# A change to a kernel

A Trainium2 kernel in raw Bass. Each change is traced through the code before it is run; then its result is given, and at the end why.

## The inputs

From the reference program:

~~~python
kernel_name = 'mk_recurrent_d2_jaxref_r8_8aaf3b'
~~~

The reference program's inputs, by name, type and shape:

~~~text
L0_attn_hidden: float32 [1, 2048, 128]
L0_attn_norm1_w: float32 [128]
L0_attn_norm2_w: float32 [128]
L0_attn_g_wq: float32 [128, 128]
L0_attn_g_kv_down: float32 [128, 32]
L0_attn_g_k_up: float32 [32, 32]
L0_attn_g_v_up: float32 [32, 32]
L0_attn_g_wo: float32 [128, 128]
L0_attn_l_wq: float32 [128, 128]
L0_attn_l_wk: float32 [128, 32]
L0_attn_l_wv: float32 [128, 32]
L0_attn_l_wo: float32 [128, 128]
L0_ffn_shared_up: float32 [1, 128, 512]
L0_ffn_shared_down: float32 [1, 512, 128]
L0_ffn_routed_up: float32 [8, 128, 512]
L0_ffn_routed_down: float32 [8, 512, 128]
L0_ffn_router_w: float32 [128, 8]
L1_attn_Uq: float32 [8, 16, 32]
L1_attn_Vq: float32 [8, 32, 16]
L1_attn_bq: float32 [8, 16]
L1_attn_Uk: float32 [8, 16, 32]
L1_attn_Vk: float32 [8, 32, 16]
L1_attn_bk: float32 [8, 16]
L1_attn_Uv: float32 [8, 16, 32]
L1_attn_Vv: float32 [8, 32, 16]
L1_attn_bv: float32 [8, 16]
L1_ffn_gate_w: float32 [8, 128]
L1_ffn_experts_gate_up: float32 [8, 352, 128]
L1_ffn_experts_down: float32 [8, 128, 176]
L1_ffn_shared_gate_w: float32 [352, 128]
L1_ffn_shared_up_w: float32 [352, 128]
L1_ffn_shared_down_w: float32 [128, 352]
L1_ffn_shared_expert_gate_w: float32 [1, 128]
~~~

## The kernel

This version passes the check below. Parts that the changes do not touch are left out, as marked.

~~~python
from contextlib import ExitStack
import concourse.bass as bass
from concourse import mybir
P = 128
T = 2048
GT = 512
TPG = GT // P
NG = T // GT
NT = T // P
HQ, HKV, HD = 16, 4, 8
HQK = HQ + HKV
H1, HD1 = 8, 16
WIN = 32
LW = P + WIN
NQK = HQK * HD
NQKV = NQK + HKV * HD
KS0 = 9 * HD
KS1 = 6 * HD1
KM1 = KS1 + 2
F0, FC0 = 512, 4
E0 = 8
I1, IC1 = 176, 88
E1 = 10
# ... lines 24 to 40 left out
class PrepSems:
    def __init__(self, sem, prefix):
        self.cen = sem(prefix + "_cen")
# ... lines 44 to 72 left out
        self.pTc = sem(prefix + "_pTc")
# ... lines 74 to 81 left out
class AttSems:
    def __init__(self, sem, prefix):
        self.vst = sem(prefix + "_vst")
        self.score = sem(prefix + "_score")
        self.prob = sem(prefix + "_prob")
        self.mask = sem(prefix + "_mask")
        self.pv = sem(prefix + "_pv")
# ... lines 89 to 92 left out
class MaxSems:
    def __init__(self, sem, prefix):
        self.mx = sem(prefix + "_mx")
        self.mxr = sem(prefix + "_mxr")
        self.mn = sem(prefix + "_mn")
        self.mnT = sem(prefix + "_mnT")
        self.mnTc = sem(prefix + "_mnTc")
        self.row = sem(prefix + "_row")
class MoeSems:
    def __init__(self, sem, prefix):
        self.up = sem(prefix + "_up")
        self.act = sem(prefix + "_act")
        self.hid = sem(prefix + "_hid")
        self.dn = sem(prefix + "_dn")
        self.acc = sem(prefix + "_acc")
# ... lines 108 to 112 left out
def build(nc, A):
    F32, BF = mybir.dt.float32, mybir.dt.bfloat16
    ALU, ACT, AX = mybir.AluOpType, mybir.ActivationFunctionType, mybir.AxisListType
    ds = bass.ds
    V, S_, PE_, G_ = nc.vector, nc.scalar, nc.tensor, nc.gpsimd
    ctx = ExitStack()
    with ctx:
        def sb(name, shape, dt=F32):
            return ctx.enter_context(nc.sbuf_tensor("sb_" + name, shape, dt))
        def sem(name):
            return ctx.enter_context(nc.semaphore(name))
        x_all = sb("x_all", [P, NT, P])
        xnT_all = sb("xnT_all", [P, T])
        s_all = sb("s_all", [P, NT, P])
        o_all = sb("o_all", [P, NT, P])
        acc = sb("acc", [P, NT, P])
        v_all = sb("v_all", [P, NT, 8, VW])
        stack = sb("stack", [P, HQK, T], BF)
        ring = sb("ring", [P, 4, 1024])
        gates = sb("gates", [P, NT, E1])
# ... lines 133 to 143 left out
        rw0 = sb("rw0", [P, E0])
        rw1 = sb("rw1", [P, E0 + 1])
# ... lines 146 to 149 left out
        vst = sb("vst", [P, 2, 4, 32])
        oT = sb("oT", [P, 2, GT])
# ... lines 152 to 154 left out
        aT_st = sb("aT_st", [P, GT])
        yT_st = sb("yT_st", [P, GT])
# ... lines 157 to 161 left out
        cen = rr[:, TPG * NQK:TPG * NQK + GT].rearrange("p (t n) -> p t n", t=TPG)
        res1 = rr[:, 0:TPG * 2 * P].rearrange("p (t n) -> p t n", t=TPG)
        st80 = sb("st80", [P, 3, TPG * HQK])
        parts = sb("parts", [P, TPG, 6, P], BF)
        parts0 = parts[:, :, :, :].rearrange("p t a n -> p t (a n)")[:, :, 0:3 * NQK]\
            .rearrange("p t (a n) -> p t a n", a=3)
        parts1 = parts[:, :, :, :].rearrange("p t (a q) n -> p t a (q n)", q=2)
        kparts = sb("kparts", [P, TPG, 3 * 32], BF)
        pT = sb("pT", [P, 6, GT], BF)
        rden = sb("rden", [P, TPG, 4])
        lg = sb("lg", [P, NT, E0 + 1])
# ... lines 173 to 179 stand in the diff
        zerob = sb("zerob", [P, GT], BF)
        ps = ctx.enter_context(nc.psum_tensor("ps", [P, 8, 512], F32))
        ps_bf = ps[:, :, :].rearrange("p b n -> p (b n)").bitcast(BF)
        scr = nc.dram_tensor("parts_dram", (3, NG, P, 6, GT), BF, kind="Internal").ap()
        q0s, k0s = stack[:, 0:HQ, :], stack[:, HQ:HQK, :]
        q1s, k1s = stack[:, 0:H1, :], stack[:, H1:2 * H1, :]
        lrV = ring[:, 0, 0:3 * 2 * P].rearrange("p (m c n) -> p m c n", m=3, c=2)
        lrU = ring[:, 1, 0:3 * 2 * P].rearrange("p (m c n) -> p m c n", m=3, c=2)
        s_const, s_x, s_identb = sem("s_const"), sem("s_x"), sem("s_identb")
        s_fold, s_foldc, s_vones = sem("s_fold"), sem("s_foldc"), sem("s_vones")
        SG = PrepSems(sem, "p")
        AG, AL, AB = AttSems(sem, "ag"), AttSems(sem, "al"), AttSems(sem, "ab")
        MX = MaxSems(sem, "mx")
        M0, M1 = MoeSems(sem, "m0"), MoeSems(sem, "m1")
        w0, w1 = [sem("w0_0"), sem("w0_1")], [sem("w1_0"), sem("w1_1")]
        s_stk1, s_zero = sem("s_stk1"), sem("s_zero")
        R0, R1 = RouteSems(sem, "r0"), RouteSems(sem, "r1")
        s_cleared, s_silu, s_prod, s_y, s_out = sem("s_cleared"), sem("s_silu"), sem("s_prod"), sem("s_y"), sem("s_out")
        block = ctx.enter_context(nc.Block())
        consts = [(ident[:, :], A.ident), (tri[:, :], A.tri),
                  (band[:, :], A.band), (cosT[:, :, :, :], A.cosT), (sinT[:, :, :, :], A.sinT),
                  (normw[:, :], A.normw), (kvdT[:, :], A.kvdT), (kvup[:, :], A.kvup),
                  (wqkv[:, 0, 0:P], A.g_wq), (wqkv[:, 1, :], A.l_wqkv), (wo[:, :, :], A.wo),
                  (rw0[:, :], A.router0), (rw1[:, :], A.router1), (lrV, A.lrV), (lrU, A.lrU),
                  (bias1[:, :], A.bias1)]
        ALL_CONST = 16 * len(consts)
        def grp(buf, it):
            return buf[:, ds(TPG * it, TPG), :]
        def cols(it):
            return ds(GT * it, GT)
        def dve_rstd(dve, link, src, stat, inv_n, eps, sq_done, var, std_done, n):
            dve.wait_ge(sq_done, n)
            link(V.tensor_reduce(stat[0], src, AX.X, ALU.add))
            V.tensor_scalar(stat[1], stat[0], inv_n, eps, ALU.mult, ALU.add).then_inc(var, 1)
# ... lines 214 to 219 left out
        def dve_layernorm(dve, S, link, n, src, copies, keep=None):
            last = V.tensor_reduce(st4[:, 0, :], src, AX.X, ALU.add)
            if keep is not None:
                last = V.tensor_copy(keep, src)
            link(last)
            link(V.tensor_scalar(st4[:, 1, :], st4[:, 0, :], -1.0 / P, None, ALU.mult))
            V.tensor_tensor(cen, src, over(st4[:, 1, :], P), ALU.add).then_inc(S.cen, 1)
# ... lines 227 to 229 left out
            V.tensor_tensor(xn_st[:, :, :], cen, over(st4[:, 0, :], P), ALU.mult).then_inc(S.xn, 1)
            dve.wait_ge(S.xn, n + 1)
        def act_layernorm(act, S, n):
            act.wait_ge(S.cen, n + 1)
            S_.activation(SQ_LN, cen, ACT.Square).then_inc(S.sq, 1)
            act.wait_ge(S.var, n + 1)
            S_.activation(st4[:, 2, :], st4[:, 1, :], ACT.Sqrt).then_inc(S.std, 1)
        def dve_rms(dve, S, link, n, src):
            dve_rstd(dve, link, SQ_LN, STAT4, 1.0 / P, RMS_EPS, S.sq2, S.var2, S.std2, n + 1)
            V.tensor_tensor(y_st, src, over(st4[:, 0, :], P), ALU.mult).then_inc(S.y, 1)
# ... lines 240 to 269 left out
        def dve_rope_split(dve, S, link, n, it, layer):
            dve.wait_ge(S.qkvc, 2 * n + 2)
            full = [P, TPG, HQK, HD]
            half = [P, TPG, HQK, HD // 2]
# ... lines 274 to 277 left out
            V.tensor_tensor(ro.rearrange("p t (h d) -> p t h d", d=HD), x, cs.broadcast_to(full),
                            ALU.mult).then_inc(S.dch, 1)
            V.tensor_tensor(w[:, :, :, 0:HD:2], x[:, :, :, 1:HD:2], sn[:, :, :, 0:HD:2].broadcast_to(half),
                            ALU.mult).then_inc(S.dch, 1)
# ... lines 282 to 284 left out
            V.tensor_tensor(ro, ro, rt, ALU.add).then_inc(S.ro, 1)
# ... lines 286 to 288 left out
            V.tensor_tensor(rt.rearrange("p t (h d) -> p (t h) d", d=HD),
                            ro.rearrange("p t (h d) -> p (t h) d", d=HD),
                            over(st80[:, 0, :], HD), ALU.mult).then_inc(S.rn, 1)
# ... lines 292 to 300 left out
        def act_rope_split(act, S, n):
# ... lines 302 to 312 left out
            S_.activation(pT[:, 0:3, :].rearrange("p a n -> p (a n)"), ps_bf[:, 6 * 1024:6 * 1024 + 3 * GT],
                          ACT.Copy).then_inc(S.pTc, 1)
            S_.activation(pT[0:96, 3, :], ps_bf[0:96, 6 * 1024 + 3 * GT:8 * 1024], ACT.Copy).then_inc(S.pTc, 1)
        def pe_parts0(pe, S, n):
            pe.wait_ge(S.kp, n + 1)
            wait_past(pe, S.pTc, 2 * n)
# ... lines 319 to 326 left out
        def sp_stack0(sp, S, n, it, layer, used, total):
            if used is not None:
                sp.wait_ge(used, total)
            sp.wait_ge(S.pTc, 2 * n + 2)
            sp.dma_start(scr[layer, ds(it, 1), :, 0:3, :].rearrange("o p a t -> p (o a) t"), pT[:, 0:3, :]).then_inc(S.scr, 16)
            sp.dma_start(scr[layer, ds(it, 1), 0:96, 3:4, :].rearrange("o p a t -> p (o a) t"), pT[0:96, 3:4, :]).then_inc(S.scr, 16)
            sp.wait_ge(S.scr, 32 * n + 32)
            for a in range(3):
                for b in range(3):
                    r = (3 * a + b) * HD
                    sp.dma_start(q0s[r:r + HD, :, cols(it)],
                                 scr[layer, ds(it, 1), :, a, :].rearrange("o (h d) t -> d (o h) t", d=HD)).then_inc(S.stk, 16)
                    sp.dma_start(k0s[r:r + HD, :, cols(it)],
                                 scr[layer, ds(it, 1), 32 * b:32 * b + 32, 3, :].rearrange("o (h d) t -> d (o h) t", d=HD)).then_inc(S.stk, 16)
# ... lines 341 to 347 left out
        def att0_score(pe, A_, n, g, kv, kb, q0, first):
            w = GT - q0
            for u in range(2):
                if not first:
                    pe.wait_ge(A_.prob, 2 * n + u - 1)
# ... lines 353 to 356 left out
                last.then_inc(A_.score, 1)
        def att0_pv(pe, A_, n, par, bank, q0, masked, first, last_set):
            w = GT - q0
            pe.wait_ge(A_.vst, n + 1)
            if masked is not None:
                pe.wait_ge(A_.mask, masked)
            else:
                pe.wait_ge(A_.prob, 2 * n + 2)
# ... lines 365 to 368 left out
            last.then_inc(A_.pv, 1)
# ... lines 370 to 380 left out
        def dve_out(dve, A_, c, bank, pv_done):
            dve.wait_ge(A_.pv, pv_done)
            if c >= 2:
                dve.wait_ge(A_.fin, c - 1)
            V.tensor_copy(oT[:, c % 2, :], ps[:, bank, :]).then_inc(A_.oT, 1)
        def dve_normalise(dve, A_, c, bank, g, col, hd):
            dve.wait_ge(A_.fin, c + 1)
            src = ps[:, bank, :].rearrange("p (t h d) -> p t h d", t=TPG, h=4)
            if c:
                dve.wait_ge(A_.o, c)
            V.reciprocal(rden[:, :, :], src[:, :, :, hd]).then_inc(A_.och, 1)
            dve.wait_ge(A_.och, c + 1)
            V.tensor_tensor(
                o_all[:, TPG * g:TPG * (g + 1), col:col + 4 * hd].rearrange("p t (h d) -> p t h d", h=4),
                src[:, :, :, 0:hd], rden[:, :, :].unsqueeze(3).broadcast_to([P, TPG, 4, hd]),
                ALU.mult).then_inc(A_.o, 1)
# ... lines 397 to 400 left out
        def act_oproj(act, S, n, it, done, last):
            act.wait_ge(done, last)
            wait_past(act, S.oT, n)
            S_.activation(xn_st[:, :, :], grp(o_all, it), ACT.Copy).then_inc(S.ost, 1)
# ... lines 405 to 415 left out
        def dve_oproj(dve, S, n, it):
            dve.wait_ge(S.op, n + 1)
            V.tensor_tensor(cen, ps[:, 4, :].rearrange("p (t n) -> p t n", t=TPG), grp(s_all, it),
                            ALU.add).then_inc(S.ores, 1)
        def loc_score(pe, t, kv, w, first):
            n = 4 * t + kv
            if not first:
                pe.wait_ge(AL.prob, n - 1)
# ... lines 424 to 427 left out
            last.then_inc(AL.score, 1)
        def loc_exp(act, t, kv, w, late):
            n = 4 * t + kv
            act.wait_ge(AL.score, n + 1)
            if late:
                act.wait_ge(AL.pv, n - 3)
            b = 2 * (kv % 2)
            S_.activation(ring[:, kv, 0:4 * w].rearrange("p (b q) -> p b q", b=2), ps[:, b:b + 2, 0:2 * w],
                          ACT.Exp, scale=float(HD) ** -0.5).then_inc(AL.prob, 1)
        def loc_mask(dve, t, kv, w):
            dve.wait_ge(AL.prob, 4 * t + kv + 1)
            d = ring[:, kv, 0:4 * w].rearrange("p (h q) -> p h q", h=4)
            V.tensor_tensor(d, d, band[:, 0:w].unsqueeze(1).broadcast_to([P, 4, w]), ALU.mult).then_inc(AL.mask, 1)
        def loc_pv(pe, t, par, kv, w, tile0):
            pe.wait_ge(AL.mask, 4 * t + kv + 1)
            if kv == 0:
                pe.wait_ge(AL.vst, t + 1)
# ... lines 445 to 455 left out
            last.then_inc(AL.pv, 1)
# ... lines 457 to 462 left out
        def loc_out(act, t, par):
            act.wait_ge(AL.pv, 4 * t + 4)
# ... lines 465 to 467 left out
        def loc_normalise(dve, t):
# ... lines 469 to 474 left out
            V.tensor_tensor(o_all[:, ds(t, 1), :].rearrange("p o (h d) -> p (o h) d", d=HD), src[:, :, 0:HD],
                            over(r, HD), ALU.mult).then_inc(AL.o, 1)
# ... lines 477 to 484 left out
        def route_dve(dve, R, sig):
# ... lines 486 to 489 left out
            V.nop().then_inc(R.ready, 1)
# ... lines 491 to 494 left out
            for t in range(NT):
                V.max(top[:, t, :], lg[:, t, 0:E0]).then_inc(R.ch, 1)
# ... lines 497 to 499 left out
            for t in range(NT):
                V.match_replace(pr[:, t, :], top[:, t, :], lg[:, t, 0:E0], 0.0).then_inc(R.ch, 1)
# ... lines 502 to 504 left out
            if sig:
                link(V.tensor_scalar(rs[:, 3, :], lg[:, :, E0], 1.0, None, ALU.add))
                link(V.reciprocal(gates[:, :, E0], rs[:, 3, :]))
                link(V.tensor_copy(gates[:, :, E0 + 1], gates[:, :, E0]))
            V.nop().then_inc(R.ready, 1)
        def route_act(act, R, sig):
            act.wait_ge(R.ready, 1)
            last = S_.activation(lg[:, :, 0:E0], lg[:, :, 0:E0], ACT.Exp)
            if sig:
                last = S_.activation(lg[:, :, E0], lg[:, :, E0], ACT.Exp, scale=-1.0)
            last.then_inc(R.ex, 1)
        def moe_down(pe, M, n, par, k, chunks, lhs, slot, first):
            pe.wait_ge(M.hid, 2 * n + 2)
            if not first:
                pe.wait_ge(M.acc, n - 1)
            for t in range(TPG):
                for c in range(chunks):
                    last = PE_.matmul(ps[:, 4 + par, t * P:(t + 1) * P], lhs(c, t),
                                      wdn[0:k, slot, c, :], start=(c == 0), stop=(c == chunks - 1),
                                      skip_group_check=True)
            last.then_inc(M.dn, 1)
        def moe_add(dve, M, n, par, g, gate, late):
            dve.wait_ge(M.dn, n + 1)
            if late:
                dve.wait_ge(M.acc, n)
            for t in range(TPG):
                a = acc[:, TPG * g + t, :]
                y = ps[:, 4 + par, t * P:(t + 1) * P]
                if gate is None:
                    last = V.tensor_tensor(a, y, a, ALU.add)
                else:
                    last = V.scalar_tensor_tensor(out=a, in0=y, scalar=gate(TPG * g + t), in1=a,
                                                  op0=ALU.mult, op1=ALU.add)
            last.then_inc(M.acc, 1)
        def hid0(par, c, lo, n):
            return ring[:, 2 * par + c // 2, (c % 2) * GT + lo:(c % 2) * GT + lo + n]
        def up0(pe, n, g, slot, first):
            for c in range(FC0):
                if c % 2 == 0 and not first:
                    pe.wait_ge(M0.hid, 2 * n - 1 + c // 2)
                last = PE_.matmul(ps[:, c, :], wup[:, slot, c * P:(c + 1) * P], xnT_all[:, g * GT:(g + 1) * GT],
                                  start=True, stop=True)
                if c % 2:
                    last.then_inc(M0.up, 1)
        def gelu0(act, n, par, late):
            for u in range(2):
                act.wait_ge(M0.up, 2 * n + u + 1)
                if u == 0 and late:
                    act.wait_ge(M0.dn, n - 1)
                S_.activation(ring[:, 2 * par + u, :], ps[:, 2 * u:2 * u + 2, :].rearrange("p b n -> p (b n)"),
# ... lines 555 to 561 stand in the diff
                if not first and c == 2:
                    pe.wait_ge(M1.hid, 2 * n)
                last = PE_.matmul(ps[0:IC1, c, :], wup[:, slot, c * IC1:(c + 1) * IC1],
# ... lines 565 to 570 stand in the diff
                act.wait_ge(M1.hid, 2 * n - 2)
            S_.activation(ring[0:IC1, 2 * par, :], ps[0:IC1, 0:2, :].rearrange("p b n -> p (b n)"),
                          ACT.Silu).then_inc(M1.act, 1)
        def mult1(dve, n, par, late):
            dve.wait_ge(M1.act, n + 1)
            dve.wait_ge(M1.up, 2 * n + 2)
            if late:
                dve.wait_ge(M1.dn, n - 1)
            V.tensor_tensor(ring[0:IC1, 2 * par + 1, :], ring[0:IC1, 2 * par, :],
                            ps[0:IC1, 2:4, :].rearrange("p b n -> p (b n)"), ALU.mult).then_inc(M1.hid, 2)
        def down1(pe, n, par, slot, first):
            moe_down(pe, M1, n, par, IC1, 2,
                     lambda c, t: ring[0:IC1, 2 * par + 1, c * GT + t * P:c * GT + (t + 1) * P], slot, first)
        NU1 = 2 * NG
        NKB = NT
# ... lines 586 to 611 stand in the diff
            V.tensor_copy(mparts[:, 0, :], mneg[:, 1, :]).then_inc(MX.mn, 1)
            dve.wait_ge(MX.mn, 4 * u + 3)
            V.tensor_tensor(mparts[:, 1, :], mneg[:, 1, :], mparts[:, 0, :], ALU.subtract).then_inc(MX.mn, 1)
        def max_tail_pe(pe, u, bank):
            pe.wait_ge(MX.mn, 4 * u + 4)
            PE_.transpose(ps_bf[0:32, bank * 1024:bank * 1024 + P], mparts[:, :, :].rearrange("p a m -> p (a m)"),
                          identb[:, :]).then_inc(MX.mnT, 1)
        def max_tail_act(act, u, bank):
            act.wait_ge(MX.mnT, u + 1)
            if u:
                act.wait_ge(MX.row, ROW * u)
            S_.activation(mT[:, :], ps_bf[0:32, bank * 1024:bank * 1024 + P], ACT.Copy).then_inc(MX.mnTc, 1)
        def max_tail_sp(sp, u):
            h0, q0 = where1(u)
            sp.wait_ge(MX.mnTc, u + 1)
            for a in range(2):
# ... lines 628 to 643 stand in the diff
                if late:
# ... lines 645 to 658 stand in the diff
                           skip_group_check=True)
        B1 = (1, 2, 3, 5)
        def act_layer1(act, S, it):
            n = NG + it
            act_oproj(act, S, n, it, AL.o, NT)
            act_layernorm(act, S, n)
            act.wait_ge(S.xnT, n + 1)
            S_.activation(aT_st[:, :], ps[:, 0, :], ACT.Copy).then_inc(S.xnTc, 1)
            act.wait_ge(S.xnTc, 2 * n + 1)
            S_.activation(xnT_all[:, cols(it)], aT_st[:, :], ACT.Copy).then_inc(S.xnTc, 1)
            act.wait_ge(S.lg, n + 1)
            S_.activation(lg[:, ds(TPG * it, TPG), :],
                          ps[:, 4, 0:TPG * (E0 + 1)].rearrange("p (t e) -> p t e", t=TPG), ACT.Copy).then_inc(S.lgc, 1)
            act.wait_ge(S.qkvc, 2 * (n + NG) + 2)
            S_.activation(v_all[:, ds(TPG * it, TPG), :, 0:HD1],
                          qkv_st[:, :, 2 * P:3 * P].rearrange("p t (h d) -> p t h d", d=HD1),
# ... lines 675 to 681 left out
            for half, bank in ((0, 6), (1, 0)):
                S_.activation(pT[:, 3 * half:3 * half + 3, :].rearrange("p a n -> p (a n)"),
                              ps_bf[:, bank * 1024:bank * 1024 + 3 * GT], ACT.Copy).then_inc(S.pTc, 1)
        def pe_layer1(pe, S, it):
            n = NG + it
            pe.wait_ge(S.pTc, 2 * (n + NG))
# ... lines 688 to 691 left out
            for t in range(TPG):
                last = PE_.matmul(ps[:, B1[t], 0:3 * P], aT_st[:, t * P:(t + 1) * P], wl1[:, :],
# ... lines 694 to 696 left out
            for t in range(TPG):
                last = PE_.matmul(ps[:, 4, t * (E0 + 1):(t + 1) * (E0 + 1)], aT_st[:, t * P:(t + 1) * P],
# ... lines 699 to 702 left out
            for half, bank in ((0, 6), (1, 0)):
                for a in range(3):
                    for t in range(TPG):
                        at = bank * 1024 + a * GT + t * P
                        last = PE_.transpose(ps_bf[:, at:at + P], parts1[:, t, a, half * P:(half + 1) * P],
# ... lines 708 to 710 left out
        def dve_layer1(dve, S, link, it):
# ... lines 712 to 714 left out
            link(V.tensor_tensor(cen, cen, grp(acc, it), ALU.mult))
            link(V.tensor_tensor(cen, grp(x_all, it), cen, ALU.add))
            dve_layernorm(dve, S, link, n, cen, NG, keep=grp(x_all, it))
# ... lines 718 to 720 left out
            for t in range(TPG):
                last = V.tensor_tensor(qkv_st[:, t, :], ps[:, B1[t], 0:3 * P], bias1[:, :], ALU.add)
# ... lines 723 to 730 left out
        def sp_tail(sp):
            with sp.Fori(0, NG) as it:
                sp_stack0(sp, SG, NG + it, it, 1, AG.pv, N_SETS)
            def load(w, slot, up_src, dn_src, k, c, n_up):
                sp.dma_start(wup[:, slot, 0:n_up], up_src.rearrange("o d f -> (o d) f")).then_inc(w[slot], 16)
                sp.dma_start(wdn[0:k, slot, 0:c, :], dn_src.rearrange("o f c d -> (o f) c d")).then_inc(w[slot], 16)
            def load0(x, slot):
                load(w0, slot, A.up0[ds(x, 1)], A.dn0[ds(x, 1)], P, FC0, F0)
            load0(0, 1)
            load0(1, 0)
            sp.wait_ge(M0.dn, 4)
            load0(2, 1)
            with sp.Fori(1, E0 // 2) as i:
                sp.wait_ge(M0.dn, 8 * i)
# ... lines 745 to 750 stand in the diff
                sp.wait_ge(SG.pTc, 2 * n + 2)
                for half in range(2):
                    sp.dma_start(scr[2, ds(it, 1), :, 3 * half:3 * half + 3, :].rearrange("o p a t -> p (o a) t"),
                                 pT[:, 3 * half:3 * half + 3, :]).then_inc(SG.scr, 16)
                sp.wait_ge(SG.scr, 32 * n + 32)
                for r, (a, b) in enumerate(PRODUCTS1):
                    for dst, part in ((q1s, a), (k1s, 3 + b)):
# ... lines 758 to 774 stand in the diff
            sp.wait_ge(s_out, 16 * NG)
        def pool_tail(pool):
            G_.memset(zerob[:, :], 0.0).then_inc(s_zero, 1)
            pool.wait_ge(SG.vc, 2 * NG)
            pool.wait_ge(AG.pv, N_SETS)
            pool.wait_ge(s_zero, 1)
            def stage(t, par, first, last):
                if not first:
                    pool.wait_ge(AL.pv, 4 * t - 4)
                G_.tensor_copy(vst[:, par, :, 0:HD + 1],
                               v_all[:, ds(t, 1), 0:HKV, 0:HD + 1].rearrange("p o h d -> p (o h) d")).then_inc(AL.vst, 1)
            loc_loop(pool, stage)
            pool.wait_ge(AL.pv, 4 * NT)
            G_.memset(k1s[KS1:KM1, :, :], 1.0).then_inc(s_zero, 1)
            pool.wait_ge(s_zero, 2)
            pool.wait_ge(SG.vc, 3 * NG)
            for u in range(NU1):
                h0, _ = where1(u)
                def stage1(n, e, kb, late):
                    if late:
                        pool.wait_ge(AB.pv, n - 1)
                    G_.tensor_copy(vst[:, e, :, 0:VW],
                                   v_all[:, ds(kb, 1), h0:h0 + 4, :].rearrange("p o h d -> p (o h) d")).then_inc(AB.vst, 1)
# ... lines 798 to 800 left out
                with pool.Fori(1 if u == 0 else 0, NKB // 2) as j:
                    for e in range(2):
                        stage1(NKB * u + 2 * j + e, e, 2 * j + e, True)
        def act_tail(act):
            def prepare(it):
                act_oproj(act, SG, it, it, AG.o, N_UNITS)
                act_rms(act, SG, NG + it, cen, SG.ores, it + 1)
                S_.activation(grp(s_all, it), cen, ACT.Copy).then_inc(SG.st, 1)
# ... lines 809 to 820 left out
            for g in range(NG):
                gelu0(act, g, g % 2, g >= 2)
            with act.Fori(0, E0 // 2) as i:
                for e in range(2):
                    for g in range(NG):
                        gelu0(act, 4 + 8 * i + 4 * e + g, g % 2, True)
            act.wait_ge(M0.acc, 4 * (E0 + 1))
            S_.activation(acc[:, :, :], acc[:, :, :], ACT.Silu).then_inc(s_silu, 1)
# ... lines 829 to 834 stand in the diff
                def pair(j, late):
                    for e in range(2):
                        att1_exp(act, n0 + 2 * j + e, e, late)
                pair(0, u > 0)
                with act.Fori(1, 4) as j:
                    pair(j, True)
                pair(4, True)
                if u + 1 < NU1:
# ... lines 843 to 861 stand in the diff
                if k:
                    down(*units[k - 1])
            down(*units[-1])
        def pe_tail(pe):
            def prepare(it):
                pe_oproj(pe, SG, it, 0)
                pe_qkv0(pe, SG, NG + it, 1)
                pe_parts0(pe, SG, NG + it)
            over_groups(pe, prepare)
            pe.wait_ge(SG.stk, 2 * NG * STK0)
            pe.wait_ge(SG.pTc, 4 * NG)
            pe.wait_ge(AG.o, N_UNITS)
            loc_score(pe, 0, 0, LW, True)
            def tile(t, par, first, last):
                w = P if last else LW
                for kv in range(HKV):
                    if kv + 1 < HKV:
                        loc_score(pe, t, kv + 1, w, first and kv == 0)
                    elif not last:
                        loc_score(pe, t + 1, 0, P if isinstance(t, int) and t == NT - 2 else LW, False)
# ... lines 882 to 887 left out
            def up(n, g, slot, first):
                up0(pe, n, g, slot, first)
            def down(n, g, slot, first):
                down0(pe, n, g % 2, slot, first or (isinstance(n, int) and n < 2))
            pe.wait_ge(w0[1], 32)
            pe_moe([(g, g, 1, g == 0) for g in range(NG)], up, down)
            with pe.Fori(0, E0 // 2) as i:
                pe.wait_ge(w0[0], 32 * i + 32)
                units = [(4 + 8 * i + g, g, 0, False) for g in range(NG)]
                more = [(8 + 8 * i + g, g, 1, False) for g in range(NG)]
                def up_(n, g, slot, first):
                    if slot and g == 0:
                        pe.wait_ge(w0[1], 32 * i + 64)
                    up0(pe, n, g, slot, first)
# ... lines 902 to 940 stand in the diff
                att1_clear(pe, bank)
                with pe.Fori(0, 4) as j:
                    pair(j, 0)
                if u:
                    fin_transposes(pe, AB, u - 1, other)
                pair(4, 1)
                if u + 1 < NU1:
                    if u:
                        pe.wait_ge(AB.o, u)
                    max_tail_pe(pe, u + 1, other)
                with pe.Fori(5, 7) as j:
# ... lines 952 to 971 stand in the diff
                dve_oproj(dve, SG, it, it)
                dve_rms(dve, SG, link, NG + it, cen)
                dve_rope_split(dve, SG, link, NG + it, it, 1)
                assert link.k == K_L, link.k
            over_groups(dve, prepare)
            def tile(t, par, first, last):
                w = P if last else LW
                for kv in range(HKV):
# ... lines 980 to 985 left out
            for g in range(NG):
                moe_add(dve, M0, g, g % 2, g, None, g > 0)
            with dve.Fori(0, E0 // 2) as i:
                for e in range(2):
                    for g in range(NG):
                        moe_add(dve, M0, 4 + 8 * i + 4 * e + g, g % 2, g,
                                lambda t: gates[:, t, ds(2 * i + e, 1)], True)
            dve.wait_ge(s_silu, 1)
            with dve.Fori(0, NG) as it:
                link = Chain(dve, SG.dch, NG * (K_G + K_L) + it * K_B)
                dve_layer1(dve, SG, link, it)
# ... lines 997 to 1028 stand in the diff
                        moe_add(dve, M1, m, mg % 2, mg, gate1(2 * i + me), not (first and k == 1))
# ... lines 1030 to 1043 stand in the diff
                sp.dma_start(x_all[:, TPG * g:TPG * (g + 1), :],
                             A.x[GT * g:GT * (g + 1), :].rearrange("(t p) d -> p t d", p=P)).then_inc(s_x, 16)
            for dst, src in consts:
                sp.dma_start(dst, src).then_inc(s_const, 16)
            over_groups(sp, lambda it: sp_stack0(sp, SG, it, it, 0, None, None))
            sp_tail(sp)
        @block.gpsimd
        def _(pool):
            G_.memset(v_all[:, :, :, :], 1.0).then_inc(s_vones, 1)
            G_.memset(vst[:, :, :, :], 0.0).then_inc(s_vones, 1)
            pool.wait_ge(s_vones, 2)
            pool.wait_ge(SG.vc, NG)
            def stage_v(n, par, kb, kv, late):
                if late:
                    pool.wait_ge(AG.pv, n - 1)
                G_.tensor_copy(vst[:, par, 0:1, 0:HD + 1],
                               v_all[:, ds(kb, 1), kv, 0:HD + 1]).then_inc(AG.vst, 1)
            for c, g, kv, n0 in plan0():
                for i in range(4):
                    stage_v(n0 + i, i % 2, TPG * g + i, kv, n0 + i >= 2)
                if g:
                    with pool.Fori(0, 2 * g) as j:
# ... lines 1066 to 1069 left out
        def _(act):
# ... lines 1071 to 1077 left out
            def prepare(it):
                act_layernorm(act, SG, it)
                act_rms(act, SG, it, xn_st[:, :, :], SG.xn, it + 1)
                S_.activation(grp(s_all, it), xn_st[:, :, :], ACT.Copy)
# ... lines 1082 to 1085 left out
                S_.activation(grp(acc, it), xn_st[:, :, :], ACT.Copy).then_inc(SG.st, 1)
# ... lines 1087 to 1089 left out
                S_.activation(lg[:, ds(TPG * it, TPG), 0:E0],
                              ps[:, 4, 0:TPG * E0].rearrange("p (t e) -> p t e", t=TPG), ACT.Copy).then_inc(SG.lgc, 1)
            over_groups(act, prepare)
            def exps(n, u, par, w, late):
                act.wait_ge(AG.score, 2 * n + u + 1)
                if late:
                    act.wait_ge(AG.pv, n - 1)
                S_.activation(ring[:, 2 * par + u, 0:2 * w].rearrange("p (h q) -> p h q", h=2),
                              ps[:, 2 * u:2 * u + 2, 0:w], ACT.Exp, scale=float(HD) ** -0.5).then_inc(AG.prob, 1)
# ... lines 1099 to 1109 left out
        def _(pe):
            pe.wait_ge(s_const, ALL_CONST)
            PE_.matmul(ps[:, 5, 0:2 * HKV * HD], kvdT[:, :], kvup[:, :], start=True, stop=True).then_inc(s_fold, 1)
# ... lines 1113 to 1133 left out
            pe.wait_ge(SG.pTc, 2 * NG)
# ... lines 1135 to 1137 left out
            for c, g, kv, n0 in units:
                bank = 4 + c % 2
# ... lines 1140 to 1170 left out
        def _(dve):
# ... lines 1172 to 1179 left out
            for c, g, kv, n0 in plan0():
                if c:
                    dve_out(dve, AG, c - 1, 4 + (c - 1) % 2, n0)
                for i in range(4):
                    w = GT - P * i
                    for u in range(2):
                        dve.wait_ge(AG.prob, 2 * (n0 + i) + u + 1)
                        d = ring[:, 2 * (i % 2) + u, 0:2 * w].rearrange("p (h q) -> p h q", h=2)[:, :, 0:P]
                        V.tensor_tensor(d, d, tri[:, :].unsqueeze(1).broadcast_to([P, 2, P]),
                                        ALU.mult).then_inc(AG.mask, 1)
# ... lines 1190 to 1194 left out
def _arrays(i):
# ... lines 1196 to 1216 left out
    up1 = np.concatenate([g1, u1], axis=1).transpose(0, 2, 1)
    dn1 = np.concatenate([f["L1_ffn_experts_down"], sd.reshape(P, 2, I1).transpose(1, 0, 2)])
    dn1 = dn1.transpose(0, 2, 1).reshape(E1, 2, IC1, P).transpose(0, 2, 1, 3)
    dn0 = np.concatenate([f["L0_ffn_shared_down"], f["L0_ffn_routed_down"]])
    a = dict(
# ... lines 1222 to 1237 left out
        up1=up1, dn1=dn1,
# ... lines 1239 to 1242 left out
        self.band, self.bias1, self.cosT, self.dn0, self.dn1, self.g_wq = (a[x] for x in ("band", "bias1", "cosT", "dn0", "dn1", "g_wq"))
        self.ident, self.kvdT, self.kvup, self.l_wqkv, self.lrU, self.lrV = (a[x] for x in ("ident", "kvdT", "kvup", "l_wqkv", "lrU", "lrV"))
        self.normw, self.router0, self.router1, self.sinT, self.tri, self.up0 = (a[x] for x in ("normw", "router0", "router1", "sinT", "tri", "up0"))
        self.up1, self.wo, self.x = (a[x] for x in ("up1", "wo", "x"))
def kernel(**inputs):
# ... lines 1248 to 1251 left out
    A = Arrays({name[3:]: nc.dram_tensor(name, a.shape, mybir.dt.from_np(a.dtype), kind="ExternalInput").ap()
                for name, a in arrays.items()})
    A.out = nc.dram_tensor("out_x", (T, P), mybir.dt.float32, kind="ExternalOutput").ap()
# ... lines 1255 to 1257 left out
~~~

## The check

Each version is built for the chip and then run in the instruction-level simulator with its race detector on. The run must end, and the outputs must be finite and agree with the reference within bounds. A version can fail by a data race, a semaphore race, a deadlock, NaN or inf, wrong values, a read of memory that it has not written, or a refusal by the build. The simulator fills memory that was never written with NaN and refuses most reads of bytes that still belong to an earlier tile.

## Change 1, to the kernel above

~~~diff
--- before.py
+++ after.py
@@ -173,7 +173,7 @@
         rs = sb("rs", [P, 4, NT])
         top = sb("top", [P, NT, 8])
         pr = sb("pr", [P, NT, 8])
-        mxp = sb("mxp", [P, 16, 4])
+        mxp = sb("mxp", [P, 2, 16, 4])
         mneg = sb("mneg", [P, 2, 16])
         mparts = sb("mparts", [P, 2, 16], BF)
         mT = sb("mT", [32, P], BF)
@@ -555,7 +555,7 @@
                               ACT.Gelu).then_inc(M0.hid, 1)
         def down0(pe, n, par, slot, first):
             moe_down(pe, M0, n, par, P, FC0, lambda c, t: hid0(par, c, t * P, P), slot, first)
-        def up1(pe, n, g, slot, first):
+        def up1(pe, n, g, slot, first, beside=None):
             for c in range(4):
                 if not first and c == 0:
                     pe.wait_ge(M1.act, n)
@@ -565,6 +565,8 @@
                                   xnT_all[:, g * GT:(g + 1) * GT], start=True, stop=True)
                 if c % 2:
                     last.then_inc(M1.up, 1)
+                if beside:
+                    beside(c)
         def silu1(act, n, par, late):
             act.wait_ge(M1.up, 2 * n + 1)
             if late:
@@ -586,26 +588,24 @@
         ROW = 8 * 16
         def where1(u):
             return 4 * (u // NG), GT * (u % NG)
-        def max_item(pe, u, s, j, e, first):
+        def max_product(pe, u, s, j, e, kc):
             h0, q0 = where1(u)
-            h = h0 + 2 * s + e
-            m0 = 64 * u + 32 * s + 8 * j + 4 * e
-            for kc in range(NG):
-                if not (first and kc < 2):
-                    pe.wait_ge(MX.mxr, m0 + kc - 1)
-                PE_.matmul(ps[:, 6 + kc % 2, :], q1s[0:KS1, h, ds(q0 + P * j, P)],
-                           k1s[0:KS1, h, kc * GT:(kc + 1) * GT], start=True, stop=True).then_inc(MX.mx, 1)
+            m = 64 * u + 32 * s + 8 * j + 4 * e + kc
+            pe.wait_ge(MX.mxr, m + 1)
+            PE_.matmul(ps[:, 6 + kc % 2, :], q1s[0:KS1, ds(h0 + e + 2 * s, 1), ds(q0 + P * j, P)].rearrange("p o q -> p (o q)"),
+                       k1s[0:KS1, ds(h0 + e + 2 * s, 1), kc * GT:(kc + 1) * GT].rearrange("p o q -> p (o q)"),
+                       start=True, stop=True).then_inc(MX.mx, 1)
         def max_reduce(dve, u, s, j, e):
             m0 = 64 * u + 32 * s + 8 * j + 4 * e
             for kc in range(NG):
                 dve.wait_ge(MX.mx, m0 + kc + 1)
-                V.tensor_reduce(mxp[:, ds(4 * (2 * s + e) + j, 1), kc:kc + 1],
+                V.tensor_reduce(mxp[:, u % 2, ds(4 * e + 8 * s + j, 1), kc:kc + 1],
                                 ps[:, 6 + kc % 2, :].unsqueeze(1), AX.X, ALU.max).then_inc(MX.mxr, 1)
         def max_tail_dve(dve, u):
-            dve.wait_ge(MX.mxr, 64 * u + 64)
+            dve.wait_ge(MX.mxr, 64 * u + 66)
             if u:
                 dve.wait_ge(MX.mnT, u)
-            V.tensor_reduce(mneg[:, 0, :], mxp[:, :, :], AX.X, ALU.max).then_inc(MX.mn, 1)
+            V.tensor_reduce(mneg[:, 0, :], mxp[:, u % 2, :, :], AX.X, ALU.max).then_inc(MX.mn, 1)
             dve.wait_ge(MX.mn, 4 * u + 1)
             V.tensor_scalar(mneg[:, 1, :], mneg[:, 0, :], -1.0, None, ALU.mult).then_inc(MX.mn, 1)
             dve.wait_ge(MX.mn, 4 * u + 2)
@@ -628,16 +628,14 @@
                 for h in range(4):
                     sp.dma_start(q1s[KS1 + a:KS1 + a + 1, h0 + h, q0:q0 + GT],
                                  mT[16 * a + 4 * h:16 * a + 4 * h + 4, :]).then_inc(MX.row, 16)
-        def att1_score(pe, n, u, kb, first):
+        def att1_score(pe, n, u, kb, w, first=False):
             h0, q0 = where1(u)
-            for w in range(2):
-                if not first:
-                    pe.wait_ge(AB.prob, 2 * n + w - 1)
-                for j in range(2):
-                    h = 2 * w + j
-                    last = PE_.matmul(ps[:, h, :], k1s[0:KM1, h0 + h, ds(P * kb, P)],
-                                      q1s[0:KM1, h0 + h, q0:q0 + GT], start=True, stop=True)
-                last.then_inc(AB.score, 1)
+            if not first:
+                pe.wait_ge(AB.prob, 2 * n + w - 1)
+            for h in (2 * w, 2 * w + 1):
+                last = PE_.matmul(ps[:, h, :], k1s[0:KM1, h0 + h, ds(P * kb, P)],
+                                  q1s[0:KM1, h0 + h, q0:q0 + GT], start=True, stop=True)
+            last.then_inc(AB.score, 1)
         def att1_exp(act, n, par, late):
             for w in range(2):
                 act.wait_ge(AB.score, 2 * n + w + 1)
@@ -645,14 +643,16 @@
                     act.wait_ge(AB.pv, n - 1)
                 S_.activation(ring[:, 2 * par + w, :], ps[:, 2 * w:2 * w + 2, :].rearrange("p b n -> p (b n)"),
                               ACT.Exp, scale=float(HD1) ** -0.5).then_inc(AB.prob, 1)
-        def att1_pv(pe, n, par, bank):
-            pe.wait_ge(AB.vst, n + 1)
-            pe.wait_ge(AB.prob, 2 * n + 2)
-            for h in range(4):
+        def att1_pv(pe, n, par, bank, w):
+            if w == 0:
+                pe.wait_ge(AB.vst, n + 1)
+            pe.wait_ge(AB.prob, 2 * n + w + 1)
+            for h in (2 * w, 2 * w + 1):
                 last = PE_.matmul(ps[32 * h:32 * h + 32, bank, :], vst[:, par, h, :],
-                                  ring[:, 2 * par + h // 2, (h % 2) * GT:(h % 2 + 1) * GT],
+                                  ring[:, 2 * par + w, (h % 2) * GT:(h % 2 + 1) * GT],
                                   start=False, stop=True, skip_group_check=True)
-            last.then_inc(AB.pv, 1)
+            if w:
+                last.then_inc(AB.pv, 1)
         def att1_clear(pe, bank):
             for h in range(4):
                 PE_.matmul(ps[32 * h:32 * h + 32, bank, :], zerob[:, 0:32], zerob[:, :], start=True, stop=False,
@@ -745,6 +745,11 @@
                 load0(1 + 2 * i, 0)
                 sp.wait_ge(M0.dn, 8 * i + 4)
                 load0(2 + 2 * i, 1)
+            def load1(x, slot):
+                load(w1, slot, A.up1[ds(x, 1)], A.dn1[ds(x, 1)], IC1, 2, 4 * IC1)
+            sp.wait_ge(M0.dn, 4 * (E0 + 1))
+            load1(0, 0)
+            load1(1, 1)
             with sp.Fori(0, NG) as it:
                 n = 2 * NG + it
                 sp.wait_ge(AL.o, NT)
@@ -758,17 +763,12 @@
                         sp.dma_start(dst[r * HD1:(r + 1) * HD1, :, cols(it)],
                                      scr[2, ds(it, 1), :, part, :].rearrange("o (h d) t -> d (o h) t", d=HD1))\
                             .then_inc(s_stk1, 16)
-            for u in range(NU1):
-                max_tail_sp(sp, u)
-            def load1(x, slot):
-                load(w1, slot, A.up1[ds(x, 1)], A.dn1[ds(x, 1)], IC1, 2, 4 * IC1)
-            sp.wait_ge(M0.dn, 4 * (E0 + 1))
-            load1(0, 0)
-            load1(1, 1)
             with sp.Fori(1, E1 // 2) as i:
                 for e in range(2):
                     sp.wait_ge(M1.dn, 8 * i + 4 * e - 4)
                     load1(2 * i + e, e)
+            for u in range(NU1):
+                max_tail_sp(sp, u)
             with sp.Fori(0, NG) as it:
                 sp.wait_ge(s_y, it + 1)
                 sp.dma_start(A.out[cols(it), :].rearrange("(t p) d -> p t d", p=P), grp(x_all, it)).then_inc(s_out, 16)
@@ -829,6 +829,15 @@
             with act.Fori(0, NG) as it:
                 act_layer1(act, SG, it)
             route_act(act, R1, True)
+            silu1(act, 0, 0, False)
+            silu1(act, 1, 1, False)
+            for n in range(2, 8):
+                silu1(act, n, n % 2, True)
+            with act.Fori(1, E1 // 2) as i:
+                for k in range(8):
+                    silu1(act, 8 * i + k, k % 2, True)
+            act.wait_ge(M1.acc, 4 * E1)
+            S_.activation(acc[:, :, :], acc[:, :, :], ACT.Silu).then_inc(s_silu, 1)
             max_tail_act(act, 0, 4)
             for u in range(NU1):
                 n0 = NKB * u
@@ -843,19 +852,6 @@
                     max_tail_act(act, u + 1, 4 + (u + 1) % 2)
                 with act.Fori(5, 8) as j:
                     pair(j, True)
-            silu1(act, 0, 0, False)
-            silu1(act, 1, 1, False)
-            silu1(act, 2, 0, True)
-            silu1(act, 3, 1, True)
-            for g in range(NG):
-                silu1(act, 4 + g, g % 2, True)
-            with act.Fori(1, E1 // 2) as i:
-                for e in range(2):
-                    for g in range(NG):
-                        silu1(act, 8 * i + 4 * e + g, g % 2, True)
-            act.wait_ge(M1.acc, 4 * E1)
-            with act.Fori(0, NG) as it:
-                S_.activation(grp(acc, it), grp(acc, it), ACT.Silu).then_inc(s_silu, 1)
         def pe_moe(units, up, down):
             for k, (n, g, slot, first) in enumerate(units):
                 up(n, g, slot, first)
@@ -902,39 +898,50 @@
                 pe_moe(units + more, up_, down)
             with pe.Fori(0, NG) as it:
                 pe_layer1(pe, SG, it)
+            pe.wait_ge(SG.pTc, 6 * NG)
+            def down1_(n, g, slot, first):
+                down1(pe, n, g % 2, slot, first or (isinstance(n, int) and n < 2))
+            def pair1(i, first, beside=None):
+                pe.wait_ge(w1[0], 32 * i + 32)
+                pe.wait_ge(w1[1], 32 * i + 32)
+                pe_moe([(8 * i + 4 * e + g, g, e, first and e + g == 0) for e in range(2) for g in range(NG)],
+                       lambda n, g, e, first: up1(pe, n, g, e, first, beside and beside(4 * e + g)), down1_)
+            pair1(0, True)
             pe.wait_ge(s_stk1, 2 * len(PRODUCTS1) * 16 * NG)
-            pe.wait_ge(SG.pTc, 6 * NG)
+            for u in range(2):
+                with pe.Fori(0, 2) as s:
+                    pair1(1 + 2 * u + s, False,
+                          lambda k: lambda kc: max_product(pe, u, s, k // 2, k % 2, kc))
             pe.wait_ge(s_zero, 2)
-            def maxima(u, s, lo, hi, first=False):
-                if first:
-                    for e in range(2):
-                        max_item(pe, u, s, 0, e, e == 0)
-                    lo += 1
-                with pe.Fori(lo, hi) as j:
-                    for e in range(2):
-                        max_item(pe, u, s, j, e, False)
-            maxima(0, 0, 0, 4, True)
-            maxima(0, 1, 0, 4)
+            pe.wait_ge(M1.acc, 4 * E1)
             max_tail_pe(pe, 0, 4)
-            maxima(1, 0, 0, 4)
             pe.wait_ge(MX.row, ROW)
-            att1_score(pe, 0, 0, 0, True)
+            pe.wait_ge(M1.hid, 2 * 4 * E1)
+            for w in range(2):
+                att1_score(pe, 0, 0, 0, w, True)
             for u in range(NU1):
                 n0, bank, other = NKB * u, 4 + u % 2, 4 + (u + 1) % 2
                 def pair(j, half, last=False):
                     for e in range(2):
                         n = n0 + 2 * j + e
-                        if last and e:
-                            if u + 1 < NU1:
-                                pe.wait_ge(MX.row, ROW * (u + 2))
-                                att1_score(pe, n + 1, u + 1, 0, False)
-                        else:
-                            att1_score(pe, n + 1, u, 2 * j + e + 1, False)
-                        if half == 0 and u + 1 < NU1:
-                            max_item(pe, u + 1, 1, j, e, False)
-                        if half == 1 and u + 2 < NU1:
-                            max_item(pe, u + 2, 0, j - 4, e, False)
-                        att1_pv(pe, n, e, bank)
+                        def score(w):
+                            if not (last and e):
+                                att1_score(pe, n + 1, u, 2 * j + e + 1, w)
+                            elif u + 1 < NU1:
+                                if w == 0:
+                                    pe.wait_ge(MX.row, ROW * (u + 2))
+                                att1_score(pe, n + 1, u + 1, 0, w)
+                        def maximum(kc):
+                            if u + 2 < NU1:
+                                max_product(pe, u + 2, half, j - 4 * half, e, kc)
+                        score(0)
+                        maximum(0)
+                        score(1)
+                        maximum(1)
+                        att1_pv(pe, n, e, bank, 0)
+                        maximum(2)
+                        att1_pv(pe, n, e, bank, 1)
+                        maximum(3)
                 pe.wait_ge(MX.mnTc, u + 1)
                 if u >= 2:
                     pe.wait_ge(AB.o, u - 1)
@@ -952,20 +959,6 @@
                     pair(j, 1)
                 pair(7, 1, last=True)
             fin_transposes(pe, AB, NU1 - 1, 4 + (NU1 - 1) % 2)
-            pe.wait_ge(AB.prob, 2 * NKB * NU1)
-            pe.wait_ge(AB.o, NU1)
-            def up1_(n, g, slot, first):
-                up1(pe, n, g, slot, first)
-            def down1_(n, g, slot, first):
-                down1(pe, n, g % 2, slot, first or (isinstance(n, int) and n < 2))
-            def pair1(i, first):
-                pe.wait_ge(w1[0], 32 * i + 32)
-                pe.wait_ge(w1[1], 32 * i + 32)
-                pe_moe([(8 * i + 4 * e + g, g, e, first and e + g == 0) for e in range(2) for g in range(NG)],
-                       up1_, down1_)
-            pair1(0, True)
-            with pe.Fori(1, E1 // 2) as i:
-                pair1(i, False)
         def dve_tail(dve):
             def prepare(it):
                 link = Chain(dve, SG.dch, NG * K_G + it * K_L)
@@ -997,32 +990,16 @@
                 assert link.k == K_B, link.k
             V.memset(acc[:, :, :], 0.0).then_inc(s_cleared, 1)
             route_dve(dve, R1, True)
-            def maxima(u, s, lo=0):
-                with dve.Fori(lo, 4) as j:
-                    for e in range(2):
-                        max_reduce(dve, u, s, j, e)
-            maxima(0, 0)
-            maxima(0, 1)
-            max_tail_dve(dve, 0)
-            maxima(1, 0)
-            for u in range(NU1):
-                if u:
-                    dve_out(dve, AB, u - 1, 4 + (u - 1) % 2, NKB * u)
-                if u + 1 < NU1:
-                    maxima(u + 1, 1)
-                    max_tail_dve(dve, u + 1)
-                if u:
-                    dve_normalise(dve, AB, u - 1, 4 + (u - 1) % 2, (u - 1) % NG, 64 * ((u - 1) // NG), HD1)
-                if u + 2 < NU1:
-                    maxima(u + 2, 0)
-            dve_out(dve, AB, NU1 - 1, 4 + (NU1 - 1) % 2, NKB * NU1)
-            dve_normalise(dve, AB, NU1 - 1, 4 + (NU1 - 1) % 2, NG - 1, 64, HD1)
             def gate1(x):
                 return lambda t: gates[:, t, ds(x, 1)]
             dve.wait_ge(s_cleared, 1)
-            def pair1(i, first):
+            for _ in range(2):
+                V.nop().then_inc(MX.mxr, 1)
+            def pair1(i, first, u=None, s=None):
                 units = [(8 * i + 4 * e + g, g, e) for e in range(2) for g in range(NG)]
                 for k, (n, g, e) in enumerate(units):
+                    if u is not None:
+                        max_reduce(dve, u, s, k // 2, k % 2)
                     mult1(dve, n, g % 2, not (first and k < 2))
                     if k:
                         m, mg, me = units[k - 1]
@@ -1030,14 +1007,40 @@
                 m, mg, me = units[-1]
                 moe_add(dve, M1, m, mg % 2, mg, gate1(2 * i + me), True)
             pair1(0, True)
-            with dve.Fori(1, E1 // 2) as i:
-                pair1(i, False)
-            with dve.Fori(0, NG) as it:
-                dve.wait_ge(s_silu, it + 2)
-                V.tensor_tensor(cen, grp(o_all, it), grp(acc, it), ALU.mult).then_inc(s_prod, 1)
-                dve.wait_ge(s_prod, it + 1)
-                V.tensor_tensor(grp(x_all, it), grp(x_all, it), cen, ALU.add).then_inc(s_y, 1)
-                dve.wait_ge(s_y, it + 1)
+            for u in range(2):
+                with dve.Fori(0, 2) as s:
+                    pair1(1 + 2 * u + s, False, u, s)
+            max_tail_dve(dve, 0)
+            def maxima(u, s):
+                with dve.Fori(0, 4) as j:
+                    for e in range(2):
+                        max_reduce(dve, u, s, j, e)
+            def finish(u):
+                g = u % NG
+                dve_normalise(dve, AB, u, 4 + u % 2, g, 64 * (u // NG), HD1)
+                if u < NG:
+                    return
+                dve.wait_ge(AB.o, u + 1)
+                if g == 0:
+                    dve.wait_ge(s_silu, 2)
+                else:
+                    dve.wait_ge(s_y, g)
+                V.tensor_tensor(cen, grp(o_all, g), grp(acc, g), ALU.mult).then_inc(s_prod, 1)
+                dve.wait_ge(s_prod, g + 1)
+                V.tensor_tensor(grp(x_all, g), grp(x_all, g), cen, ALU.add).then_inc(s_y, 1)
+            for u in range(NU1):
+                if u + 1 < NU1:
+                    max_tail_dve(dve, u + 1)
+                if u:
+                    dve_out(dve, AB, u - 1, 4 + (u - 1) % 2, NKB * u)
+                if u + 2 < NU1:
+                    maxima(u + 2, 0)
+                if u:
+                    finish(u - 1)
+                if u + 2 < NU1:
+                    maxima(u + 2, 1)
+            dve_out(dve, AB, NU1 - 1, 4 + (NU1 - 1) % 2, NKB * NU1)
+            finish(NU1 - 1)
         @block.sync
         def _(sp):
             for g in range(NG):
~~~

### Trace

1. The hunks in order.
 - `mxp` becomes `[P, 2, 16, 4]`, 256 to 512 bytes per partition.
 - `up1` gains `beside(c)` after each c.
 - `max_item` becomes `max_product`: one matmul into bank 6 or 7, wait `MX.mxr >= m+1`. `max_reduce` and `max_tail_dve` use `mxp[:, u % 2]` and a wait of 64u+66.
 - `att1_score` and `att1_pv` take a half w.
 - SP: `load1(0,0)` and `load1(1,1)` go before layer-1 staging, and the load loop before `max_tail_sp`.
 - ACT: the silu block goes before `max_tail_act(0)`; one Silu covers all of `acc`.
 - PE: the layer-1 MoE goes before attention, with the products of u=0,1 inside it; the products of u+2 go inside attention.
 - DVE: two nops on `MX.mxr`, reductions inside `pair1`, `finish` joins normalise and output.

2. Do the shifted counts agree? The two nops give `mxr` = 2 + reductions done. Product m reuses the bank of m-2, so it needs m-1 reductions, hence `mxr` = m+1. m=0 and m=1 pass on the nops; m=2 needs 3, which is reduction 0. Tail u needs 64(u+1)+2 = 64u+66. All increments come from DVE in order, so no other increment can meet a wait.

3. Do both sides number products alike? In the MoE, PE passes k = 4e+g and calls `max_product(pe, u, s, k // 2, k % 2, kc)`, so m = 64u+32s+4k+kc. DVE runs `max_reduce(dve, u, s, k // 2, k % 2)` per unit k: the same order. First m = 0, last 64+32+28+3 = 127. In attention PE runs j 0..3 with half 0, then 4..7 with `j - 4*half`; DVE runs `maxima(u + 2, 0)`, then 1. The row index 4e+8s+j equals 4(2s+e)+j, the old one. The pairs are 0, then 1+2u+s = 1, 2, 3, 4, all of E1/2 = 5.

4. Can PE and DVE lock in the MoE? Unit k: up c=0, product 0, up c=1, product 1, up c=2 with wait `M1.hid >= 2n`, products 2 and 3, then down(k-1). DVE: reduce k, mult k, moe_add k-1. Up c=2 needs mult k-1, which precedes reduce k on DVE. Before reduce k, DVE runs moe_add(k-2), needing down(k-2), which PE issued before up(k). Products 2 and 3 need reductions 0 and 1 of k, whose products precede. Down(k-1) needs mult k-1. At a pair's end PE issues the last down before the next pair, so the closing moe_add finishes. This closes.

5. Loop over u in attention. DVE: tail(u+1), out(u-1), half 0, finish(u-1), half 1. Tail(u+1) waits `mnT >= u+1`: for u=0 `max_tail_pe(pe, 0, 4)` precedes; for u=3 tail_pe(3) ran in iteration 2. Out(u-1) waits for pv of u-1, finished in iteration u-1. Finish(u-1) needs fin u; PE issues `fin_transposes` before `pair(4, 1)`, which carries the half-1 products. The PE wait `AB.o >= u` comes after pair 4, whose products need only finish and some half-1 reductions. The row wait ROW*(u+2) needs tail u+1, done on DVE at the top, on PE and ACT after pair 4. At u=6 and 7 both sides omit products. No cycle.

6. `mxp` reuse. `maxima(u+2)` writes slot u%2, last read by tail u. That tail waits for `MX.mn >= 4u+1` after its read, so the read has finished. Tail u+1 reads the other slot. `mneg` and `mparts` are guarded by the `mnT` wait.

7. Are the MoE inputs and banks ready? PE waits `SG.pTc >= 6*NG` = 24 before `pair1(0)`. The last pTc copies follow the `xnT_all` and `lg` copies on ACT, which the Trainium skill (TensorE page) calls strict FIFO. They read banks 6, 7, 0 and 1. The transposes they drain read parts that DVE builds after its qkv adds, so banks 1, 2, 3 and 5 are read too. Products need `s_stk1`, waited after `pair1(0)`, before the first product. They read rows 0:96 only, while the row DMAs write 96 and 97.

8. Handover to attention. Banks 4 and 5: `M1.acc >= 40`, before `max_tail_pe`. Banks 0..3: `M1.hid >= 80`, and the mult follows silu. `ring`: exp 0 waits for the score, which follows `M1.acc` 40, so all downs have read it. `s_zero >= 2` still precedes scores.

9. Half scores and pv. Score(n+1, w) waits prob 2n+1+w, the exp of the same two banks. Pv(n, w) waits prob 2n+w+1 and reads `ring[:, 2*par+w]`. `AB.vst` is waited at w=0, and `AB.pv` rises only after w=1, so stage and exp still see whole units; the Trainium skill (TensorE page) says matmuls complete in program order.

10. SP. `M0.dn >= 36` is the total 4+32, so both weight slots are free when `load1` writes. Loop loads wait dn 8i+4e-4: i=1 gives 4 and 8, i=4 gives 28 and 32, each after the slot's last reader. Staging then runs, and `max_tail_sp` needs `mnTc`, after the MoE. Each w1 wait counts both DMAs, 32 per load. The declarations of `wup` and `wdn` are left out, so sharing of their bytes is not decided here.

11. Tail of the kernel. `s_silu` reaches 2: one in layer 0, one after `M1.acc` 40. `finish` for u=4..7 waits `AB.o >= u+1`, so both halves of `o_all` for group g stand. `cen` is reused after `s_y >= g`; SP outputs group g after `s_y` g+1. Layer-1 moe_add reads `gates` soon after `route_dve`; the `link` calls there chain writes, and the layer-0 dve_rstd uses rely on `link` waiting.

12. Operand legality. `.rearrange("p o q -> p (o q)")` merges a size-1 dim with a partial one, as `v_all[:, ds(kb, 1), h0:h0 + 4, :]` does already. `mxp[:, u % 2, ds(...), kc:kc + 1]` keeps shape [P,1,1]. GpSimd gets no PSUM operand.

13. No fault was found. The riskiest new access is the reuse of banks 6 and 7 by products, closed by `pe.wait_ge(MX.mxr, m + 1)` with the two nops; next is the early weight load, closed by `sp.wait_ge(M0.dn, 4 * (E0 + 1))`. The forecast is a pass, with residual doubt over the hidden declarations.

Verdict before the run: it passes the check (chance of passing: 85 in 100).

### Result

The version passed the check.

## Why change 1 passed

A near version deadlocked:

~~~text
DeadlockException: Deadlock detected!
simulate(): machine quiescent with 5 timeline(s) still parked — deadlock:
  Core 0: PE waits for DVE, DVE waits for PE.
  The program has branches, so an instruction said to be still to come may never run.
  Core 0: PE is stuck at I-15564 (FusedRegOps, just before kernel.py:595): mx_mxr (Sem173) is 6 and must be >= 9. DVE I-12602 (TensorReduce, kernel.py:602) adds 1 on each pass of its loop, and DVE is stuck in that loop at I-15863; 159 more instructions would add to it.
[cut]
~~~

From that version to this one:

~~~diff
--- before.py
+++ after.py
@@ -906,5 +906,5 @@
                 pe.wait_ge(w1[1], 32 * i + 32)
                 pe_moe([(8 * i + 4 * e + g, g, e, first and e + g == 0) for e in range(2) for g in range(NG)],
-                       lambda n, g, e, first: up1(pe, n, g, e, first, beside and beside(g, e)), down1_)
+                       lambda n, g, e, first: up1(pe, n, g, e, first, beside and beside(4 * e + g)), down1_)
             pair1(0, True)
             pe.wait_ge(s_stk1, 2 * len(PRODUCTS1) * 16 * NG)
@@ -912,5 +912,5 @@
                 with pe.Fori(0, 2) as s:
                     pair1(1 + 2 * u + s, False,
-                          lambda g, e: lambda kc: max_product(pe, u, s, g, e, kc))
+                          lambda k: lambda kc: max_product(pe, u, s, k // 2, k % 2, kc))
             pe.wait_ge(s_zero, 2)
             pe.wait_ge(M1.acc, 4 * E1)
@@ -1000,5 +1000,5 @@
                 for k, (n, g, e) in enumerate(units):
                     if u is not None:
-                        max_reduce(dve, u, s, g, e)
+                        max_reduce(dve, u, s, k // 2, k % 2)
                     mult1(dve, n, g % 2, not (first and k < 2))
                     if k:
~~~

The easiest place to break is the numbering of products in the layer-1 MoE. `max_product` waits for an absolute count, `pe.wait_ge(MX.mxr, m + 1)`, with m = 64u+32s+8j+4e+kc. `max_reduce` waits for `MX.mx` at m0+kc+1. Each semaphore rises by one per instruction, so units must be visited in rising m.

`pe_moe` and the DVE's `units` run e outside and g inside. Passing `4 * e + g` as k, then `k // 2, k % 2`, gives 8j+4e = 4k, so m runs 0, 1, 2 and on without gaps on both engines.

The near version passed g and e instead. Unit 0 gave m = 0 to 3: four products, four reductions, and `mxr` = 2 nops + 4 = 6. Unit 1 has g=1, e=0, so m = 8 and the wait is for 9. The message says the same: `mx_mxr` "is 6 and must be >= 9". By the code the DVE's next reduction waits for `MX.mx` 9 while only 4 products exist; that this is its parked instruction is likely, since the printed part of the message does not give its wait.

The deciding rule, from the code: a wait on an absolute count stands for the right product only if issue order follows the numbering without gaps. The message shows one such wait that the skipped numbers left unmet.

The trace in hindsight. The forecast was right. Step 3 decided it: "PE passes k = 4e+g" and DVE "runs `max_reduce(dve, u, s, k // 2, k % 2)` per unit k: the same order". Step 2 supplied the shifted counts and step 4 the interlock with the MoE units.

One remark is false, without changing the verdict: step 10 puts staging after the loop loads ("Staging then runs"), while the diff puts it after `load1(1, 1)` and before the load loop, as step 1 says. The order matters, since the loop's load at i=2 waits for `M1.dn` 12, which needs pair 1, and PE waits for `s_stk1` before pair 1. Step 10 also left sharing of the bytes of `wup` and `wdn` open because their declarations are left out, and step 11 rested on the left-out `Chain` code for the `gates` writes; the simulator pass settles both for this build's run, and nothing about the chip.

To carry over. When a loop body with absolute semaphore counts is moved into another loop nest, run the new nest's first two units by hand: the number computed by each wait that stands for a unit's own product or result must rise by the same steps as the increments issued, on both engines.
